# A change to a kernel

A Trainium2 kernel in Tile for eight cores. Each change is traced through the code before it is run; then its result is given, and at the end why.

## The reference

~~~python
import numpy as np
import jax
import jax.numpy as jnp
def _softmax(x, axis=-1):
    return jax.nn.softmax(x, axis=axis)
def _gelu(x):
    return jax.nn.gelu(x, approximate=True)
def _silu(x):
    return jax.nn.silu(x)
def _sigmoid(x):
    return jax.nn.sigmoid(x)
def _layernorm(x, axis=-1, eps=1e-05):
    m = jnp.mean(x, axis=axis, keepdims=True)
    v = jnp.var(x, axis=axis, keepdims=True)
    return (x - m) / jnp.sqrt(v + eps)
def _scatter_add(tgt, idx, src, axis=0):
    return tgt.at[idx].add(src)
def _segment_sum(src, seg, n):
    return jax.ops.segment_sum(src, seg, n)
kernel_name = 'mk_seq_preln_d1_jaxref_r8_e00280'
def setup_float32(seed: int=0):
    np.random.seed(seed)
    _w = jnp.asarray
    def _L0_attn_setup():
        import jax, jax.numpy as jnp
        import numpy as np
        D_MODEL = 128
        N_HEADS = 16
        D_HEAD = D_MODEL // N_HEADS
        RPE_HIDDEN = 32
        def _rpe_bias(T, w1, b1, w2, b2):
            pos = jnp.arange(T, dtype=jnp.float32)
            rel = pos[:, None] - pos[None, :]
            rel = jnp.sign(rel) * jnp.log1p(jnp.abs(rel))
            h = jax.nn.relu(rel[..., None] * w1[0] + b1)
            bias = h @ w2 + b2
            return jnp.transpose(bias, (2, 0, 1))
        key = jax.random.key(0)
        ks = jax.random.split(key, 8)
        B, T = (2, 256)
        s = lambda fan_in: 1.0 / np.sqrt(fan_in)
        return {'x': jax.random.normal(ks[0], (B, T, D_MODEL), dtype=jnp.float32), 'w_qkv': jax.random.uniform(ks[1], (D_MODEL, 3 * D_MODEL), jnp.float32, -s(D_MODEL), s(D_MODEL)), 'b_qkv': jnp.zeros((3 * D_MODEL,), jnp.float32), 'w_out': jax.random.uniform(ks[2], (D_MODEL, D_MODEL), jnp.float32, -s(D_MODEL), s(D_MODEL)), 'b_out': jnp.zeros((D_MODEL,), jnp.float32), 'w1_rpe': jax.random.uniform(ks[3], (1, RPE_HIDDEN), jnp.float32, -1.0, 1.0), 'b1_rpe': jax.random.uniform(ks[4], (RPE_HIDDEN,), jnp.float32, -1.0, 1.0), 'w2_rpe': jax.random.uniform(ks[5], (RPE_HIDDEN, N_HEADS), jnp.float32, -s(RPE_HIDDEN), s(RPE_HIDDEN)), 'b2_rpe': jnp.zeros((N_HEADS,), jnp.float32)}
    _L0_attn_in = _L0_attn_setup()
    def _L0_ffn_setup():
        import jax, jax.numpy as jnp
        import numpy as np
        TOP_K = 2
        key = jax.random.key(0)
        k0, k1, k2, k3, k4 = jax.random.split(key, 5)
        B, S, D, H, E = (4, 256, 128, 256, 8)
        x = jax.random.normal(k0, (B, S, D), dtype=jnp.float32)
        router_w = jax.random.normal(k1, (E, D), dtype=jnp.float32) * D ** (-0.5)
        w_gate = jax.random.normal(k2, (E, D, H), dtype=jnp.float32) * D ** (-0.5)
        w_up = jax.random.normal(k3, (E, D, H), dtype=jnp.float32) * D ** (-0.5)
        w_down = jax.random.normal(k4, (E, H, D), dtype=jnp.float32) * H ** (-0.5)
        return {'x': x, 'router_w': router_w, 'w_gate': w_gate, 'w_up': w_up, 'w_down': w_down}
    _L0_ffn_in = _L0_ffn_setup()
    _d = {'L0_attn_x': _L0_attn_in['x'], 'L0_attn_w_qkv': _L0_attn_in['w_qkv'], 'L0_attn_b_qkv': _L0_attn_in['b_qkv'], 'L0_attn_w_out': _L0_attn_in['w_out'], 'L0_attn_b_out': _L0_attn_in['b_out'], 'L0_attn_w1_rpe': _L0_attn_in['w1_rpe'], 'L0_attn_b1_rpe': _L0_attn_in['b1_rpe'], 'L0_attn_w2_rpe': _L0_attn_in['w2_rpe'], 'L0_attn_b2_rpe': _L0_attn_in['b2_rpe'], 'L0_ffn_router_w': _L0_ffn_in['router_w'], 'L0_ffn_w_gate': _L0_ffn_in['w_gate'], 'L0_ffn_w_up': _L0_ffn_in['w_up'], 'L0_ffn_w_down': _L0_ffn_in['w_down']}
    _x0 = _d['L0_attn_x']
    _d['L0_attn_x'] = jax.random.normal(jax.random.fold_in(jax.random.key(0), 1), (4, 1024, 128), dtype=_x0.dtype)
    del _x0
    return _d
def reference_float32(L0_attn_x, L0_attn_w_qkv, L0_attn_b_qkv, L0_attn_w_out, L0_attn_b_out, L0_attn_w1_rpe, L0_attn_b1_rpe, L0_attn_w2_rpe, L0_attn_b2_rpe, L0_ffn_router_w, L0_ffn_w_gate, L0_ffn_w_up, L0_ffn_w_down):
    def _L0_attn_ref(x, w_qkv, b_qkv, w_out, b_out, w1_rpe, b1_rpe, w2_rpe, b2_rpe):
        import jax, jax.numpy as jnp
        import numpy as np
        D_MODEL = 128
        N_HEADS = 16
        D_HEAD = D_MODEL // N_HEADS
        RPE_HIDDEN = 32
        def _rpe_bias(T, w1, b1, w2, b2):
            pos = jnp.arange(T, dtype=jnp.float32)
            rel = pos[:, None] - pos[None, :]
            rel = jnp.sign(rel) * jnp.log1p(jnp.abs(rel))
            h = jax.nn.relu(rel[..., None] * w1[0] + b1)
            bias = h @ w2 + b2
            return jnp.transpose(bias, (2, 0, 1))
        B, T, C = x.shape
        qkv = x @ w_qkv + b_qkv
        q, k, v = jnp.split(qkv, 3, axis=-1)
        def heads(t):
            return jnp.transpose(t.reshape(B, T, N_HEADS, D_HEAD), (0, 2, 1, 3))
        q, k, v = (heads(q), heads(k), heads(v))
        scores = jnp.einsum('bhtd,bhsd->bhts', q, k) / np.sqrt(D_HEAD)
        scores = scores + _rpe_bias(T, w1_rpe, b1_rpe, w2_rpe, b2_rpe)[None]
        attn = jax.nn.softmax(scores, axis=-1)
        out = jnp.einsum('bhts,bhsd->bhtd', attn, v)
        out = jnp.transpose(out, (0, 2, 1, 3)).reshape(B, T, C)
        return out @ w_out + b_out
    def _L0_ffn_ref(x, router_w, w_gate, w_up, w_down):
        import jax, jax.numpy as jnp
        import numpy as np
        TOP_K = 2
        B, S, D = x.shape
        E = router_w.shape[0]
        xt = x.reshape(-1, D)
        logits = xt @ router_w.T
        topk_vals, topk_idx = jax.lax.top_k(logits, TOP_K)
        g = jax.nn.sigmoid(topk_vals)
        g = g / (g.sum(axis=-1, keepdims=True) + 1e-10)
        out = jnp.zeros_like(xt)
        for e in range(E):
            ge = jnp.sum(jnp.where(topk_idx == e, g, jnp.zeros_like(g)), axis=-1)
            h = jax.nn.silu(xt @ w_gate[e]) * (xt @ w_up[e])
            out = out + ge[:, None] * (h @ w_down[e])
        return out.reshape(B, S, D)
    x = L0_attn_x
    x = x + _L0_attn_ref(_layernorm(x, axis=-1), L0_attn_w_qkv, L0_attn_b_qkv, L0_attn_w_out, L0_attn_b_out, L0_attn_w1_rpe, L0_attn_b1_rpe, L0_attn_w2_rpe, L0_attn_b2_rpe)
    x = x + _L0_ffn_ref(_layernorm(x, axis=-1), L0_ffn_router_w, L0_ffn_w_gate, L0_ffn_w_up, L0_ffn_w_down)
    return x
_drawn_inputs = setup_float32
def setup_float32(seed=0):
    import zlib
    import numpy as np
    out = dict(_drawn_inputs(seed))
    spreads = {'L0_attn_b_qkv': (0.0, 0.1), 'L0_attn_b_out': (0.0, 0.1), 'L0_attn_b2_rpe': (0.0, 0.8)}
    factors = {'L0_attn_b1_rpe': 5.084}
    for name, (base, spread) in spreads.items():
        noise = np.random.default_rng([zlib.crc32(name.encode()), seed]).standard_normal(out[name].shape)
        drawn = base * np.exp(spread * noise) if base else spread * noise
        out[name] = jnp.asarray(drawn.astype(out[name].dtype))
    for name, factor in factors.items():
        out[name] = (out[name] * factor).astype(out[name].dtype)
    return out
def setup_inputs():
    return {k: jnp.asarray(v).astype(jnp.bfloat16) for k, v in setup_float32(0).items()}
def reference(**inputs):
    out = reference_float32(**{k: v.astype(jnp.float32) for k, v in inputs.items()})
    return jax.tree.map(lambda v: v.astype(jnp.bfloat16), out)
~~~

## The kernel

This version passes the check below.

~~~python
import contextlib
import numpy as np
import concourse.bass as bass
from concourse import mybir
F32 = mybir.dt.float32
BF16 = mybir.dt.bfloat16
U32 = mybir.dt.uint32
ACT = mybir.ActivationFunctionType
ALU = mybir.AluOpType
ET = mybir.EngineType
H = 16
TR = 896
NW = 640
def input_shard_spec():
    return {"L0_attn_x": (("core_a", "core_b"), None, None)}
def _bf16(a):
    import ml_dtypes
    return np.asarray(a, np.float32).astype(ml_dtypes.bfloat16)
def _consts(nc):
    def grp(off):
        r = np.concatenate([np.arange(NW) + off, np.arange(NW) + 512 + off]).astype(np.float32)
        rel = (np.sign(r) * np.log1p(np.abs(r))).astype(np.float32)
        return np.repeat(rel.reshape(2, 1, NW), 32, axis=1).reshape(64, NW)
    relc = np.concatenate([grp(-511), grp(-1023), grp(1)], axis=0)
    hm = np.zeros((128, 16), np.float32)
    for h in range(H):
        hm[8 * h : 8 * h + 8, h] = 1.0 / np.sqrt(8.0)
    pack = np.concatenate(
        [np.eye(128, dtype=np.float32), hm, np.tile(np.arange(8, dtype=np.float32), (128, 1))], axis=1
    )
    return (
        nc.inline_tensor(np.ascontiguousarray(relc), name="relc"),
        nc.inline_tensor(np.ascontiguousarray(pack), name="cpack"),
        nc.inline_tensor(_bf16(np.concatenate([np.eye(128), np.eye(128)[::-1]], axis=1)), name="identb"),
    )
def _rep(ap, n):
    return bass.AP(ap.tensor, ap.offset, [[0, n]] + [list(d) for d in ap.ap])
def kernel(tc, ins, outs):
    nc = tc.nc
    out = outs[0]
    x = ins["L0_attn_x"]
    relc_d, cpack_d, identb_d = _consts(nc)
    eg_d = [nc.dram_tensor("eg0", [32, NW], BF16), nc.dram_tensor("eg1", [32, NW], BF16)]
    with contextlib.ExitStack() as es:
        cst = es.enter_context(tc.tile_pool(name="cst", bufs=1))
        wk = es.enter_context(tc.tile_pool(name="wk", bufs=3))
        pp = es.enter_context(tc.tile_pool(name="pp", bufs=8))
        pq = es.enter_context(tc.tile_pool(name="pq", bufs=4))
        ps = es.enter_context(tc.tile_pool(name="ps", bufs=2, space=bass.MemoryType.PSUM))
        pm = es.enter_context(tc.tile_pool(name="pm", bufs=2, space=bass.MemoryType.PSUM))
        po = es.enter_context(tc.tile_pool(name="po", bufs=1, space=bass.MemoryType.PSUM))
        def psS(dtype=F32):
            return ps.tile([128, 1024 if dtype == F32 else 2048], dtype, tag="S", name="S")
        def psM(dtype=F32):
            return pm.tile([128, 512 if dtype == F32 else 1024], dtype, tag="M", name="M")
        def ct(shape, dtype, name):
            return cst.tile(shape, dtype, name=name)
        relo = ct([64, NW], F32, "relo")
        relt = ct([128, NW], F32, "relt")
        xt = ct([128, 8, 128], BF16, "xt")
        pid = nc.sync.partition_id()
        half = pid % 2
        t0 = half * 512
        nc.sync.dma_start(out=xt[:, 0, :], in_=x[0, bass.ds(t0, 128), :])
        nc.sync.dma_start(
            out=xt[:, 1:4, :], in_=x[0, bass.ds(t0 + 128, 384), :].rearrange("(n p) c -> p n c", p=128)
        )
        nc.sync.dma_start(
            out=xt[:, 4:8, :], in_=x[0, bass.ds(512 - t0, 512), :].rearrange("(n p) c -> p n c", p=128)
        )
        nc.sync.dma_start(out=relt[64:128, :], in_=relc_d[bass.ds(half * 64 + 64, 64), :])
        w1c = ct([128, 1], BF16, "w1c")
        b1c = ct([128, 1], BF16, "b1c")
        w2c = ct([128, 16], BF16, "w2c")
        b2c = ct([32, 1], BF16, "b2c")
        wqkv = ct([128, 384], BF16, "wqkv")
        identbj = ct([128, 256], BF16, "identb_s")
        bqk = ct([128, 3], BF16, "bqk")
        nc.scalar.dma_start(out=relo[:], in_=relc_d[0:64, :])
        nc.scalar.dma_start(out=w1c[:], in_=_rep(ins["L0_attn_w1_rpe"].rearrange("o h -> h o"), 4))
        nc.scalar.dma_start(out=b1c[:], in_=_rep(ins["L0_attn_b1_rpe"].rearrange("(h o) -> h o", o=1), 4))
        warm = ct([1, 2], F32, "warm")
        warm2 = ct([1, 2], F32, "warm2")
        nc.vector.memset(warm[:], 0.5)
        nc.scalar.activation(out=warm2[:], in_=warm[:], func=ACT.Exp)
        nc.scalar.dma_start(out=wqkv[:], in_=ins["L0_attn_w_qkv"][:, :])
        nc.scalar.dma_start(out=identbj[:], in_=identb_d[:, :])
        nc.scalar.dma_start(out=bqk[:], in_=ins["L0_attn_b_qkv"].rearrange("(k p) -> p k", p=128))
        identb = identbj[:, 0:128]
        identj = identbj[:, 128:256]
        warmp = ct([1, 2], F32, "warmp")
        nc.gpsimd.tensor_tensor(out=warmp[:], in0=warm[:], in1=warm[:], op=ALU.pow)
        nc.gpsimd.dma_start(out=w2c[:], in_=_rep(ins["L0_attn_w2_rpe"][:, :], 4))
        nc.gpsimd.dma_start(out=b2c[:], in_=_rep(ins["L0_attn_b2_rpe"].rearrange("(h o) -> h o", o=1), 2))
        nhalf = ct([128, 8], F32, "nhalf")
        nc.vector.memset(nhalf[:], -0.5)
        ones1 = ct([1, 128], BF16, "ones1")
        nc.vector.memset(ones1[:], 1.0)
        w2b = ct([128, 2, 16], F32, "w2b")
        nc.vector.memset(w2b[:], 0.0)
        vaug = ct([128, 8, H, 9], BF16, "vaug")
        nc.vector.memset(vaug[:], 1.0)
        w1f = ct([128, 1], F32, "w1f")
        b1f = ct([128, 1], F32, "b1f")
        b2f = ct([32, 1], F32, "b2f")
        w2h = ct([128, 2, 16], BF16, "w2h")
        cpack = ct([128, 152], F32, "cpack_s")
        nc.gpsimd.dma_start(out=cpack[:], in_=cpack_d[:, :])
        identf = cpack[:, 0:128]
        hmask = cpack[:, 128:144]
        iota8 = cpack[:, 144:152]
        nc.vector.tensor_copy(out=w1f[:], in_=w1c[:])
        nc.vector.tensor_copy(out=b1f[:], in_=b1c[:])
        def rpe_weights():
            for c in range(4):
                s = slice(32 * c, 32 * c + 32)
                nc.vector.tensor_copy(out=w2b[s, c % 2, :], in_=w2c[s, :])
            nc.vector.tensor_copy(out=b2f[:], in_=b2c[:])
            nc.gpsimd.tensor_copy(out=w2h[:], in_=w2b[:])
        hid = ct([128, NW], F32, "hid")
        egs = [ct([32, NW], BF16, "egs0"), ct([32, NW], BF16, "egs1")]
        tab = [ct([128, H, TR], BF16, "tab0"), ct([128, H, TR], BF16, "tab1")]
        def bias_hid(reg, rel):
            s = slice(64 * reg, 64 * reg + 64)
            nc.scalar.activation(out=hid[s, :], in_=rel, func=ACT.Relu, scale=w1f[s, :], bias=b1f[s, :])
        def bias_mm0(f, a, b):
            for c in range(a, b):
                nc.tensor.matmul(
                    out=f[0:32, 128 * c : 128 * c + 128],
                    lhsT=w2b[0:64].rearrange("p a b -> p (a b)"),
                    rhs=hid[0:64, 128 * c : 128 * c + 128],
                    start=True,
                    stop=True,
                )
        def bias_hid1():
            s = slice(64, 128)
            nc.gpsimd.tensor_scalar(
                out=hid[s, :], in0=relt[s, :], scalar1=w1f[s, :], scalar2=b1f[s, :], op0=ALU.mult, op1=ALU.add
            )
            nc.gpsimd.tensor_scalar(out=hid[s, :], in0=hid[s, :], scalar1=0.0, scalar2=None, op0=ALU.max)
        hhi = ct([128, NW], BF16, "hhi")
        hlo = ct([128, NW], BF16, "hlo")
        def bias_split():
            s = slice(64, 128)
            nc.gpsimd.tensor_copy(out=hhi[s, :], in_=hid[s, :])
            nc.gpsimd.tensor_tensor(out=hlo[s, :], in0=hid[s, :], in1=hhi[s, :], op=ALU.subtract)
        def bias_mm_split(a, b):
            s = slice(64, 128)
            f = psM()
            for i, hh in enumerate((hhi, hlo)):
                nc.tensor.matmul(
                    out=f[0:32, 0 : b - a],
                    lhsT=w2h[s].rearrange("p a b -> p (a b)"),
                    rhs=hh[s, a:b],
                    start=(i == 0),
                    stop=(i == 1),
                )
            return f
        def bias_exp(reg, f, a=0, b=NW):
            nc.scalar.activation(out=egs[reg][:, a:b], in_=f[0:32, 0 : b - a], func=ACT.Exp, bias=b2f[:])
        def bias_out(reg):
            nc.sync.dma_start(out=eg_d[reg][:, :], in_=egs[reg][:])
        def table(reg, c0, c1, h0=0, h1=H):
            g = c0 // 512
            src = eg_d[reg][16 * g + h0 : 16 * g + h1, c0 - 512 * g : c1 - 512 * g]
            src = bass.AP(src.tensor, src.offset, [[1, 128]] + [list(d) for d in src.ap])
            nc.sync.dma_start(out=tab[reg][:, h0:h1, c0:c1], in_=src)
        st = ct([128, 8, 6], F32, "st")
        mv = ct([128, 8, 2], F32, "mv")
        ve = ct([128, 8], F32, "ve")
        rstd = ct([128, 8], F32, "rstd")
        xn = ct([128, 8, 128], BF16, "xn")
        xnT = ct([128, 1024], BF16, "xnT")
        def ln_bn(n):
            nc.vector.bn_stats(out=st[:, n, :], in_=xt[:, n, :])
            nc.vector.bn_aggr(out=mv[:, n, :], in_=st[:, n, :])
        def ln_rstd(a, b):
            nc.vector.tensor_scalar(
                out=ve[:, a:b], in0=mv[:, a:b, 1], scalar1=1e-5, scalar2=None, op0=ALU.add
            )
            nc.gpsimd.tensor_tensor(out=rstd[:, a:b], in0=ve[:, a:b], in1=nhalf[:, a:b], op=ALU.pow)
        def ln_apply(a, b):
            for n in range(a, b):
                nc.vector.tensor_scalar(
                    out=xn[:, n, :],
                    in0=xt[:, n, :],
                    scalar1=mv[:, n, 0:1],
                    scalar2=rstd[:, n : n + 1],
                    op0=ALU.subtract,
                    op1=ALU.mult,
                )
        def ln_transpose(a, b):
            tp = psM(BF16)
            for n in range(a, b):
                nc.tensor.transpose(out=tp[:, 128 * (n - a) : 128 * (n - a) + 128], in_=xn[:, n, :], identity=identj)
            return tp
        KT = ct([128, 1024], BF16, "KT")
        qT = ct([128, 512], BF16, "qT")
        qexp = ct([128, H, 4, 128], BF16, "qexp")
        bf = ct([128, 1], F32, "bf")
        def mm_k(ps_, a, b):
            nc.tensor.matmul(out=ps_, lhsT=wqkv[:, 128:256], rhs=xnT[:, 128 * a : 128 * b], start=True, stop=True)
        def mm_q(ps_, a, b):
            nc.tensor.matmul(out=ps_, lhsT=wqkv[:, 0:128], rhs=xnT[:, 128 * a : 128 * b], start=True, stop=True)
        def mm_v(ps_, a, b):
            for n in range(a, b):
                nc.tensor.matmul(
                    out=ps_[:, 128 * (n - a) : 128 * (n - a) + 128],
                    lhsT=xnT[:, 128 * n : 128 * n + 128],
                    rhs=wqkv[:, 256:384],
                    start=True,
                    stop=True,
                )
        def ev_q(ps_, a, b):
            n = b - a
            nc.scalar.activation(
                out=qT[:, 128 * a : 128 * b].rearrange("p (n c) -> p n c", n=n),
                in_=ps_.rearrange("p (n c) -> p n c", n=n)[:, :, ::-1],
                func=ACT.Identity,
                bias=bf[:],
            )
        def ev_v(ps_, a, b):
            nc.scalar.copy(
                out=vaug[:, a:b, :, 0:8].rearrange("p n h d -> p (n h) d"),
                in_=ps_.rearrange("p (m d) -> p m d", d=8),
            )
        def q_mask(h, a, b, eng=None):
            o_ = qexp[:, h, a:b, :].rearrange("p n c -> p (n c)")
            i_ = qT[:, 128 * a : 128 * b]
            if eng is nc.scalar:
                nc.scalar.activation(out=o_, in_=i_, func=ACT.Copy, scale=hmask[:, h : h + 1])
            else:
                nc.vector.tensor_scalar(out=o_, in0=i_, scalar1=hmask[:, h : h + 1], scalar2=None, op0=ALU.mult)
        O_tiles = {}
        P_tiles = {}
        pend_mul, pend_av = [], []
        n_mul = [0]
        def kb_of(kp_, k):
            return (3, 7)[kp_ // 2] - 2 * (kp_ % 2) - k
        def unit_qk(qt, kp_, k, o):
            S = psS()
            kb = kb_of(kp_, k)
            for i in range(2):
                nc.tensor.matmul(
                    out=S[:, 512 * i : 512 * i + 512],
                    lhsT=KT[:, 128 * kb : 128 * kb + 128],
                    rhs=qexp[:, 8 * o + 4 * i : 8 * o + 4 * i + 4, qt, :],
                    start=True,
                    stop=True,
                )
            return S
        def unit_exp(qt, kp_, k, o, S):
            key = (qt, kp_, o)
            if key not in P_tiles:
                P_tiles[key] = [pp.tile([128, 2, 8, 128], BF16, tag="P", name="P"), 0]
            e = P_tiles[key]
            nc.scalar.activation(out=e[0][:, k], in_=S[:], func=ACT.Exp)
            e[1] += 1
            if e[1] == 2:
                pend_mul.append((key, P_tiles.pop(key)[0]))
        def do_mul():
            key, P = pend_mul.pop(0)
            qt, kp_, o = key
            P2 = pq.tile([128, 2, 8, 128], BF16, tag="P2", name="P2")
            c0 = 128 * (qt + 2 * (kp_ % 2))
            nc.vector.tensor_tensor(
                out=P2[:],
                in0=P[:],
                in1=tab[kp_ // 2][:, 8 * o : 8 * o + 8, c0 : c0 + 256].rearrange("p h (k c) -> p k h c", k=2),
                op=ALU.mult,
            )
            pend_av.append((key, P2))
        av_count = {}
        def do_av():
            (qt, kp_, o), P2 = pend_av.pop(0)
            if qt not in O_tiles:
                O_tiles[qt] = po.tile([128, H, 9], F32, tag="O", name="O")
                av_count[qt] = 0
            O = O_tiles[qt]
            for k in range(2):
                for hh in range(8):
                    h = 8 * o + hh
                    nc.tensor.matmul(
                        out=O[:, h, :],
                        lhsT=P2[:, k, hh, :],
                        rhs=vaug[:, kb_of(kp_, k), h, :],
                        start=(av_count[qt] == 0 and k == 0 and hh == 0),
                        stop=(av_count[qt] >= 6 and k == 1),
                        skip_group_check=True,
                    )
            av_count[qt] += 1
            if av_count[qt] == 8:
                gens.append(post(qt, post_norm(qt)))
        def post_norm(qt):
            O = O_tiles.pop(qt)
            rec = wk.tile([128, H], F32, name="rec")
            nc.vector.reciprocal(out=rec[:], in_=O[:, :, 8])
            on = wk.tile([128, H, 8], BF16, name="on")
            nc.vector.tensor_tensor(
                out=on[:],
                in0=O[:, :, 0:8],
                in1=rec[:].rearrange("p (h o) -> p h o", o=1).to_broadcast([128, H, 8]),
                op=ALU.mult,
            )
            return on
        def post(qt, on):
            t1 = psM(BF16)
            nc.tensor.transpose(out=t1[:, 0:128], in_=on[:].rearrange("p h d -> p (h d)"), identity=identb)
            yield
            onT = wk.tile([128, 128], BF16, name="onT")
            nc.vector.tensor_copy(out=onT[:], in_=t1[:, 0:128])
            yield
            yp = psM()
            nc.tensor.matmul(out=yp[:, 0:128], lhsT=onT[:], rhs=wout[:], start=True, stop=False)
            nc.tensor.matmul(out=yp[:, 0:128], lhsT=ones1[:], rhs=brow2[:, 0, :], start=False, stop=False)
            nc.tensor.matmul(out=yp[:, 0:128], lhsT=ones1[:], rhs=brow2[:, 1, :], start=False, stop=True)
            yield
            x2 = wk.tile([128, 128], F32, name="x2")
            nc.vector.tensor_tensor(out=x2[:], in0=yp[:, 0:128], in1=xt[:, qt, :], op=ALU.add)
            st2 = wk.tile([128, 6], F32, name="st2")
            mv2 = wk.tile([128, 2], F32, name="mv2")
            nc.vector.bn_stats(out=st2[:], in_=x2[:])
            nc.vector.bn_aggr(out=mv2[:], in_=st2[:])
            rs2 = wk.tile([128, 1], F32, name="rs2")
            ve2 = wk.tile([128, 1], F32, name="ve2")
            nc.gpsimd.tensor_scalar(out=ve2[:], in0=mv2[:, 1:2], scalar1=1e-5, scalar2=None, op0=ALU.add)
            nc.gpsimd.tensor_tensor(out=rs2[:], in0=ve2[:], in1=nhalf[:, 0:1], op=ALU.pow)
            yield
            yield
            xn2 = wk.tile([128, 128], F32, name="xn2")
            nc.vector.tensor_scalar(
                out=xn2[:], in0=x2[:], scalar1=mv2[:, 0:1], scalar2=rs2[:], op0=ALU.subtract, op1=ALU.mult
            )
            yield
            t2 = psM()
            nc.tensor.transpose(out=t2[:, 0:128], in_=xn2[:], identity=identf)
            yield
            xTf = wk.tile([128, 128], F32, name="xTf")
            xTb = wk.tile([128, 128], BF16, name="xTb")
            nc.vector.tensor_copy(out=xTf[:], in_=t2[:, 0:128])
            nc.gpsimd.tensor_copy(out=xTb[:], in_=xTf[:])
            yield
            lp = psM()
            nc.tensor.matmul(out=lp[:, 0:8], lhsT=xTf[:], rhs=rwf[:], start=True, stop=True)
            yield
            lg = wk.tile([128, 8], F32, name="lg")
            nc.vector.tensor_copy(out=lg[:], in_=lp[:, 0:8])
            mx = wk.tile([128, 8], F32, name="mx")
            ix = wk.tile([128, 8], U32, name="ix")
            nc.vector.max(out=mx[:], in_=lg[:])
            nc.vector.max_index(out=ix[:], in_max=mx[:], in_values=lg[:])
            yield
            th2 = wk.tile([128, 2], F32, name="th2")
            nc.scalar.activation(out=th2[:], in_=mx[:, 0:2], func=ACT.Tanh, scale=0.5)
            ixf = wk.tile([128, 2], F32, name="ixf")
            nc.gpsimd.tensor_copy(out=ixf[:], in_=ix[:, 0:2])
            yield
            yield
            sg = wk.tile([128, 2], F32, name="sg")
            sm = wk.tile([128, 1], F32, name="sm")
            nc.vector.tensor_scalar(
                out=sg[:], in0=th2[:], scalar1=1.0, scalar2=2e-10, op0=ALU.add, op1=ALU.add, accum_out=sm[:]
            )
            nc.vector.reciprocal(out=sm[:], in_=sm[:])
            ve = nc.gpsimd if qt < 3 else nc.vector
            ve.tensor_scalar(out=sg[:], in0=sg[:], scalar1=sm[:], scalar2=0.5, op0=ALU.mult, op1=ALU.mult)
            e0 = wk.tile([128, 8], F32, name="e0")
            e1 = wk.tile([128, 8], F32, name="e1")
            ge = wk.tile([128, 8], BF16, name="ge")
            ve.tensor_scalar(
                out=e0[:], in0=iota8, scalar1=ixf[:, 0:1], scalar2=sg[:, 0:1], op0=ALU.is_equal, op1=ALU.mult
            )
            ve.tensor_scalar(
                out=e1[:], in0=iota8, scalar1=ixf[:, 1:2], scalar2=sg[:, 1:2], op0=ALU.is_equal, op1=ALU.mult
            )
            ve.tensor_tensor(out=ge[:], in0=e0[:], in1=e1[:], op=ALU.add)
            yield
            if qt < 3:
                yield
            yield
            xg = wk.tile([128, 8, 128], BF16, name="xg")
            gbs = []
            for half_ in range(2):
                gb = psM()
                gbs.append(gb)
                for i in range(4):
                    e = 4 * half_ + i
                    nc.tensor.matmul(
                        out=gb[:, 128 * i : 128 * i + 128],
                        lhsT=ge[:, e : e + 1].to_broadcast([128, 128]),
                        rhs=identb,
                        start=True,
                        stop=True,
                    )
            yield
            for half_ in range(2):
                nc.vector.tensor_tensor(
                    out=xg[:, 4 * half_ : 4 * half_ + 4, :],
                    in0=gbs[half_][:].rearrange("p (e t) -> p e t", e=4),
                    in1=xTb[:].rearrange("p (o t) -> p o t", o=1).to_broadcast([128, 4, 128]),
                    op=ALU.mult,
                )
            yield
            Y = po.tile([128, 128], F32, tag="Y", name="Y")
            gus, ths, hts = {}, {}, {}
            for j in range(10):
                if j - 1 in gus:
                    gu, th = gus.pop(j - 1), ths.pop(j - 1)
                    ag = wk.tile([128, 256], BF16, name="ag")
                    nc.vector.scalar_tensor_tensor(
                        out=ag[:], in0=th[:], scalar=1.0, in1=gu[:, 0:256], op0=ALU.add, op1=ALU.mult
                    )
                    hT = wk.tile([128, 2, 128], BF16, name="hT")
                    nc.vector.tensor_tensor(
                        out=hT[:].rearrange("p a t -> p (a t)"), in0=ag[:], in1=gu[:, 256:512], op=ALU.mult
                    )
                    hts[j - 1] = hT
                if j < 8:
                    gu = psM()
                    for k in range(2):
                        nc.tensor.matmul(
                            out=gu[:, 128 * k : 128 * k + 128],
                            lhsT=wg[:, j, 128 * k : 128 * k + 128],
                            rhs=xTb[:],
                            start=True,
                            stop=True,
                        )
                    for k in range(2):
                        nc.tensor.matmul(
                            out=gu[:, 256 + 128 * k : 256 + 128 * k + 128],
                            lhsT=wu[:, j, 128 * k : 128 * k + 128],
                            rhs=xg[:, j, :],
                            start=True,
                            stop=True,
                        )
                    th = wk.tile([128, 256], BF16, name="th")
                    nc.scalar.activation(out=th[:], in_=gu[:, 0:256], func=ACT.Tanh, scale=0.5)
                    gus[j], ths[j] = gu, th
                yield
                for e in list(hts) if j >= 9 else [j - 2]:
                    if e not in hts:
                        continue
                    hT = hts.pop(e)
                    for k in range(2):
                        nc.tensor.matmul(
                            out=Y[:],
                            lhsT=hT[:, k, :],
                            rhs=wd[:, e, k, :],
                            start=(e == 0 and k == 0),
                            stop=(e == 7 and k == 1),
                        )
                yield
            nc.vector.tensor_tensor(out=yall[:, qt, :], in0=Y[:], in1=x2[:], op=ALU.add)
            yield
        bias_hid(0, relo[:])
        ln_bn(0)
        ln_rstd(0, 1)
        rpe_weights()
        f0 = psS()
        bias_mm0(f0, 0, 1)
        ln_apply(0, 1)
        tpa = ln_transpose(0, 1)
        nc.vector.tensor_copy(out=xnT[:, 0:128], in_=tpa[:, 0:128])
        qa = psM()
        mm_q(qa[:, 0:128], 0, 1)
        mm_k(qa[:, 128:256], 0, 1)
        mm_v(qa[:, 256:384], 0, 1)
        bias_mm0(f0, 1, 5)
        nc.vector.tensor_copy(out=bf[:], in_=bqk[:, 0:1])
        for n in range(1, 4):
            ln_bn(n)
        ln_rstd(1, 4)
        bias_hid1()
        ev_q(qa[:, 0:128], 0, 1)
        nc.scalar.copy(out=KT[:, 0:128], in_=qa[:, 128:256])
        for h in range(8):
            q_mask(h, 0, 1, nc.scalar if h >= 5 else None)
        ev_v(qa[:, 256:384], 0, 1)
        bias_exp(0, f0)
        bias_out(0)
        table(0, 256, 512, 0, 8)
        table(0, 0, 256, 0, 8)
        u_order = []
        for qt in range(4):
            for kpp in ((1, 0), (2, 3)) if qt == 0 else ((0, 1), (2, 3)):
                for o in range(2):
                    for kp_ in kpp:
                        for k in (1, 0) if qt == 0 else (0, 1):
                            u_order.append((qt, kp_, k, o))
        wout = ct([128, 128], BF16, "wout")
        bout = ct([1, 128], BF16, "bout")
        rwb = ct([128, 8], BF16, "rwb")
        wg = ct([128, 8, 256], BF16, "wg")
        wu = ct([128, 8, 256], BF16, "wu")
        wd = ct([128, 8, 2, 128], BF16, "wd")
        brow = ct([1, 128], F32, "brow")
        brow2 = ct([1, 2, 128], BF16, "brow2")
        rwf = ct([128, 8], F32, "rwf")
        def prologue_rest():
            ln_apply(1, 4)
            tpb = ln_transpose(1, 4)
            ln_bn(4)
            ln_bn(5)
            nc.vector.tensor_copy(out=xnT[:, 128:512], in_=tpb[:, 0:384])
            kb_ = psM()
            mm_k(kb_[:, 0:384], 1, 4)
            ln_bn(6)
            nc.vector.tensor_copy(out=KT[:, 128:512], in_=kb_[:, 0:384])
            ln_bn(7)
            ln_rstd(4, 8)
            bias_split()
            yield
            vb = psM()
            mm_v(vb[:, 0:384], 1, 4)
            qb = psM()
            mm_q(qb[:, 0:384], 1, 4)
            for h in range(8, 14):
                q_mask(h, 0, 1)
            ev_q(qb[:, 0:384], 1, 4)
            yield
            for h in range(14, 16):
                q_mask(h, 0, 1)
            ln_apply(4, 8)
            ev_v(vb[:, 0:384], 1, 4)
            yield
            tpc = ln_transpose(4, 8)
            nc.vector.tensor_copy(out=xnT[:, 512:1024], in_=tpc[:, 0:512])
            f1 = bias_mm_split(0, 512)
            yield
            bias_exp(1, f1, 0, 512)
            kc = psM()
            mm_k(kc[:], 4, 8)
            nc.vector.tensor_copy(out=KT[:, 512:1024], in_=kc[:])
            f2 = bias_mm_split(512, NW)
            nc.gpsimd.dma_start(out=wout[:], in_=ins["L0_attn_w_out"][:, :])
            nc.gpsimd.dma_start(out=bout[:], in_=ins["L0_attn_b_out"].rearrange("(o c) -> o c", o=1))
            nc.gpsimd.dma_start(out=rwb[:], in_=ins["L0_ffn_router_w"].rearrange("e d -> d e"))
            yield
            bias_exp(1, f2, 512, NW)
            bias_out(1)
            table(0, 256, 512, 8, 16)
            table(0, 0, 256, 8, 16)
            table(1, 0, 256)
            table(1, 256, 512)
            for r in range(2):
                table(r, 512, 640)
            nc.sync.dma_start(out=wg[:], in_=ins["L0_ffn_w_gate"].rearrange("e d h -> d e h"))
            nc.sync.dma_start(out=wu[:], in_=ins["L0_ffn_w_up"].rearrange("e d h -> d e h"))
            nc.sync.dma_start(out=wd[:], in_=ins["L0_ffn_w_down"].rearrange("e (k p) d -> p e k d", p=128))
            for r in range(2):
                table(r, 640, 768)
            for r in range(2):
                table(r, 768, 896)
            vc = psM()
            mm_v(vc[:], 4, 8)
            for h in range(4):
                q_mask(h, 1, 2)
            yield
            ev_v(vc[:], 4, 8)
            for h in range(4, 8):
                q_mask(h, 1, 2)
            yield
            for h in range(8, 16):
                q_mask(h, 1, 2)
            yield
            for i in range(4):
                yield
            br = psM()
            nc.tensor.matmul(out=br[0:1, 0:128], lhsT=bqk[:, 2:3], rhs=wout[:], start=True, stop=False)
            nc.tensor.matmul(out=br[0:1, 0:128], lhsT=ones1[:, 0:1], rhs=bout[:], start=False, stop=True)
            nc.vector.tensor_copy(out=brow[:], in_=br[0:1, 0:128])
            nc.gpsimd.tensor_copy(out=brow2[:, 0, :], in_=brow[:])
            nc.gpsimd.tensor_tensor(out=brow2[:, 1, :], in0=brow[:], in1=brow2[:, 0, :], op=ALU.subtract)
            nc.gpsimd.tensor_copy(out=rwf[:], in_=rwb[:])
            yield
            yield
            for h in range(16):
                q_mask(h, 2, 4)
                if h % 2 == 1:
                    yield
        yall = ct([128, 4, 128], BF16, "yall")
        gens = []
        def step():
            for g_ in list(gens):
                with tc.high_priority():
                    if next(g_, 1):
                        gens.remove(g_)
        N = len(u_order)
        pro = prologue_rest()
        S_next = unit_qk(*u_order[0])
        for n in range(N):
            next(pro, None)
            unit_exp(*u_order[n], S_next)
            step()
            if n + 1 < N:
                S_next = unit_qk(*u_order[n + 1])
            if pend_mul and n >= 7 and (n < 17 or n % 2 == 0):
                do_mul()
            if len(pend_av) > (2 if n < 24 else 1):
                do_av()
            step()
        while pend_mul:
            do_mul()
            step()
        while pend_av:
            do_av()
        while gens:
            step()
        every = cst.tile([128, 8, 512], BF16, name="every")
        with tc.collective(replica_groups=[list(range(8))], shared_outs=[every[:]], sems=1) as cc:
            (recv,) = cc.sems
            inc = cc.remote_dma_broadcast_einops(
                every[:], yall[:].rearrange("p n c -> p (n c)"), remote_sem=recv, repeat="R p f -> S p R f"
            )
            cc.wait_inc(recv, inc, acquire=[every[:]])
        of = out.rearrange("b t c -> (b t) c").rearrange("(r q p) c -> p r q c", r=8, p=128)
        nc.sync.dma_start(out=of[:, 0:4], in_=every[:, 0:4, :].rearrange("p r (q c) -> p r q c", q=4))
        nc.scalar.dma_start(out=of[:, 4:8], in_=every[:, 4:8, :].rearrange("p r (q c) -> p r q c", q=4))
~~~

## The check

Each version is built for the chip and then run in the instruction-level simulator with its race detector on. The run must end, and the outputs must be finite and agree with the reference within bounds. A version can fail by a data race, a semaphore race, a deadlock, NaN or inf, wrong values, a read of memory that it has not written, or a refusal by the build. The simulator fills memory that was never written with NaN and refuses most reads of bytes that still belong to an earlier tile. Tile gives a tile its slot at its first write; tiles of one tag take their slots in the order in which the code first writes them, while other ready work may be reordered; a deadlock over slots is found when the kernel is built. The race detector takes semaphore waits and drains, with what follows from them, as order. Queue order serves between TensorE's matmuls and transposes, except in the row-tile case below; on another engine it does not order a compute instruction's write after an earlier compute instruction's read, whatever the distance. It also counts as data races, when nothing orders them, two engines on one PSUM bank and 32-partition quadrant, reads included; two matmuls from different row tiles of one tiling mode into one bank and quadrant; and two Pool instructions in which different Q7 cores both read or both write the same 16 partitions, the cores being counted from each operand's start partition. A wait on an engine's compute instruction covers its earlier compute instructions. Most reads of SBUF or PSUM bytes last written under another tensor's name are refused, padding included.

## Change 1, to the kernel above

~~~diff
--- before.py
+++ after.py
@@ -46,8 +46,8 @@
         wk = es.enter_context(tc.tile_pool(name="wk", bufs=3))
         pp = es.enter_context(tc.tile_pool(name="pp", bufs=8))
         pq = es.enter_context(tc.tile_pool(name="pq", bufs=4))
-        ps = es.enter_context(tc.tile_pool(name="ps", bufs=2, space=bass.MemoryType.PSUM))
-        pm = es.enter_context(tc.tile_pool(name="pm", bufs=2, space=bass.MemoryType.PSUM))
+        ps = es.enter_context(tc.tile_pool(name="ps", bufs=3, space=bass.MemoryType.PSUM))
+        pm = es.enter_context(tc.tile_pool(name="pm", bufs=1, space=bass.MemoryType.PSUM))
         po = es.enter_context(tc.tile_pool(name="po", bufs=1, space=bass.MemoryType.PSUM))
         def psS(dtype=F32):
             return ps.tile([128, 1024 if dtype == F32 else 2048], dtype, tag="S", name="S")
@@ -290,8 +290,11 @@
                     )
             av_count[qt] += 1
             if av_count[qt] == 8:
-                gens.append(post(qt, post_norm(qt)))
-        def post_norm(qt):
+                head(qt)
+        x2s = ct([128, 4, 128], F32, "x2s")
+        xTb = ct([128, 4, 128], BF16, "xTb")
+        xg = ct([128, 8, 4, 128], BF16, "xg")
+        def head(qt):
             O = O_tiles.pop(qt)
             rec = wk.tile([128, H], F32, name="rec")
             nc.vector.reciprocal(out=rec[:], in_=O[:, :, 8])
@@ -302,60 +305,45 @@
                 in1=rec[:].rearrange("p (h o) -> p h o", o=1).to_broadcast([128, H, 8]),
                 op=ALU.mult,
             )
-            return on
-        def post(qt, on):
             t1 = psM(BF16)
             nc.tensor.transpose(out=t1[:, 0:128], in_=on[:].rearrange("p h d -> p (h d)"), identity=identb)
-            yield
             onT = wk.tile([128, 128], BF16, name="onT")
             nc.vector.tensor_copy(out=onT[:], in_=t1[:, 0:128])
-            yield
             yp = psM()
             nc.tensor.matmul(out=yp[:, 0:128], lhsT=onT[:], rhs=wout[:], start=True, stop=False)
             nc.tensor.matmul(out=yp[:, 0:128], lhsT=ones1[:], rhs=brow2[:, 0, :], start=False, stop=False)
             nc.tensor.matmul(out=yp[:, 0:128], lhsT=ones1[:], rhs=brow2[:, 1, :], start=False, stop=True)
-            yield
-            x2 = wk.tile([128, 128], F32, name="x2")
-            nc.vector.tensor_tensor(out=x2[:], in0=yp[:, 0:128], in1=xt[:, qt, :], op=ALU.add)
+            x2 = x2s[:, qt, :]
+            nc.vector.tensor_tensor(out=x2, in0=yp[:, 0:128], in1=xt[:, qt, :], op=ALU.add)
             st2 = wk.tile([128, 6], F32, name="st2")
             mv2 = wk.tile([128, 2], F32, name="mv2")
-            nc.vector.bn_stats(out=st2[:], in_=x2[:])
+            nc.vector.bn_stats(out=st2[:], in_=x2)
             nc.vector.bn_aggr(out=mv2[:], in_=st2[:])
             rs2 = wk.tile([128, 1], F32, name="rs2")
             ve2 = wk.tile([128, 1], F32, name="ve2")
-            nc.gpsimd.tensor_scalar(out=ve2[:], in0=mv2[:, 1:2], scalar1=1e-5, scalar2=None, op0=ALU.add)
+            nc.vector.tensor_scalar(out=ve2[:], in0=mv2[:, 1:2], scalar1=1e-5, scalar2=None, op0=ALU.add)
             nc.gpsimd.tensor_tensor(out=rs2[:], in0=ve2[:], in1=nhalf[:, 0:1], op=ALU.pow)
-            yield
-            yield
             xn2 = wk.tile([128, 128], F32, name="xn2")
             nc.vector.tensor_scalar(
-                out=xn2[:], in0=x2[:], scalar1=mv2[:, 0:1], scalar2=rs2[:], op0=ALU.subtract, op1=ALU.mult
-            )
-            yield
+                out=xn2[:], in0=x2, scalar1=mv2[:, 0:1], scalar2=rs2[:], op0=ALU.subtract, op1=ALU.mult
+            )
             t2 = psM()
             nc.tensor.transpose(out=t2[:, 0:128], in_=xn2[:], identity=identf)
-            yield
             xTf = wk.tile([128, 128], F32, name="xTf")
-            xTb = wk.tile([128, 128], BF16, name="xTb")
             nc.vector.tensor_copy(out=xTf[:], in_=t2[:, 0:128])
-            nc.gpsimd.tensor_copy(out=xTb[:], in_=xTf[:])
-            yield
+            nc.gpsimd.tensor_copy(out=xTb[:, qt, :], in_=xTf[:])
             lp = psM()
             nc.tensor.matmul(out=lp[:, 0:8], lhsT=xTf[:], rhs=rwf[:], start=True, stop=True)
-            yield
             lg = wk.tile([128, 8], F32, name="lg")
             nc.vector.tensor_copy(out=lg[:], in_=lp[:, 0:8])
             mx = wk.tile([128, 8], F32, name="mx")
             ix = wk.tile([128, 8], U32, name="ix")
             nc.vector.max(out=mx[:], in_=lg[:])
             nc.vector.max_index(out=ix[:], in_max=mx[:], in_values=lg[:])
-            yield
             th2 = wk.tile([128, 2], F32, name="th2")
             nc.scalar.activation(out=th2[:], in_=mx[:, 0:2], func=ACT.Tanh, scale=0.5)
             ixf = wk.tile([128, 2], F32, name="ixf")
             nc.gpsimd.tensor_copy(out=ixf[:], in_=ix[:, 0:2])
-            yield
-            yield
             sg = wk.tile([128, 2], F32, name="sg")
             sm = wk.tile([128, 1], F32, name="sm")
             nc.vector.tensor_scalar(
@@ -363,7 +351,7 @@
             )
             nc.vector.reciprocal(out=sm[:], in_=sm[:])
             ve = nc.gpsimd if qt < 3 else nc.vector
-            ve.tensor_scalar(out=sg[:], in0=sg[:], scalar1=sm[:], scalar2=0.5, op0=ALU.mult, op1=ALU.mult)
+            ve.tensor_scalar(out=sg[:], in0=sg[:], scalar1=sm[:], scalar2=None, op0=ALU.mult)
             e0 = wk.tile([128, 8], F32, name="e0")
             e1 = wk.tile([128, 8], F32, name="e1")
             ge = wk.tile([128, 8], BF16, name="ge")
@@ -374,15 +362,8 @@
                 out=e1[:], in0=iota8, scalar1=ixf[:, 1:2], scalar2=sg[:, 1:2], op0=ALU.is_equal, op1=ALU.mult
             )
             ve.tensor_tensor(out=ge[:], in0=e0[:], in1=e1[:], op=ALU.add)
-            yield
-            if qt < 3:
-                yield
-            yield
-            xg = wk.tile([128, 8, 128], BF16, name="xg")
-            gbs = []
             for half_ in range(2):
                 gb = psM()
-                gbs.append(gb)
                 for i in range(4):
                     e = 4 * half_ + i
                     nc.tensor.matmul(
@@ -392,66 +373,56 @@
                         start=True,
                         stop=True,
                     )
-            yield
-            for half_ in range(2):
                 nc.vector.tensor_tensor(
-                    out=xg[:, 4 * half_ : 4 * half_ + 4, :],
-                    in0=gbs[half_][:].rearrange("p (e t) -> p e t", e=4),
-                    in1=xTb[:].rearrange("p (o t) -> p o t", o=1).to_broadcast([128, 4, 128]),
+                    out=xg[:, 4 * half_ : 4 * half_ + 4, qt, :],
+                    in0=gb[:].rearrange("p (e t) -> p e t", e=4),
+                    in1=xTb[:, qt : qt + 1, :].to_broadcast([128, 4, 128]),
                     op=ALU.mult,
                 )
-            yield
-            Y = po.tile([128, 128], F32, tag="Y", name="Y")
-            gus, ths, hts = {}, {}, {}
-            for j in range(10):
-                if j - 1 in gus:
-                    gu, th = gus.pop(j - 1), ths.pop(j - 1)
-                    ag = wk.tile([128, 256], BF16, name="ag")
-                    nc.vector.scalar_tensor_tensor(
-                        out=ag[:], in0=th[:], scalar=1.0, in1=gu[:, 0:256], op0=ALU.add, op1=ALU.mult
-                    )
-                    hT = wk.tile([128, 2, 128], BF16, name="hT")
-                    nc.vector.tensor_tensor(
-                        out=hT[:].rearrange("p a t -> p (a t)"), in0=ag[:], in1=gu[:, 256:512], op=ALU.mult
-                    )
-                    hts[j - 1] = hT
-                if j < 8:
-                    gu = psM()
-                    for k in range(2):
+        def ffn(q0, q1, Y):
+            nt = q1 - q0
+            steps = [(e, k) for e in range(8) for k in range(2)]
+            per = 1 if nt > 2 else 4 // nt
+            cnt = 0
+            for i in range(0, 16, per):
+                gu = psS()
+                w = 128 * nt
+                for m in range(2):
+                    for jj in range(per):
+                        e, k = steps[i + jj]
+                        rhs = xTb[:, q0:q1, :] if m == 0 else xg[:, e, q0:q1, :]
                         nc.tensor.matmul(
-                            out=gu[:, 128 * k : 128 * k + 128],
-                            lhsT=wg[:, j, 128 * k : 128 * k + 128],
-                            rhs=xTb[:],
+                            out=gu[:, 512 * m + w * jj : 512 * m + w * jj + w],
+                            lhsT=(wg, wu)[m][:, e, 128 * k : 128 * k + 128],
+                            rhs=rhs.rearrange("p n t -> p (n t)"),
                             start=True,
                             stop=True,
                         )
-                    for k in range(2):
+                th = pq.tile([128, 512], BF16, tag="th", name="th")
+                nc.scalar.activation(out=th[:, 0 : w * per], in_=gu[:, 0 : w * per], func=ACT.Silu)
+                hT = pq.tile([128, 512], BF16, tag="hT", name="hT")
+                nc.vector.tensor_tensor(
+                    out=hT[:, 0 : w * per], in0=th[:, 0 : w * per], in1=gu[:, 512 : 512 + w * per], op=ALU.mult
+                )
+                for jj in range(per):
+                    e, k = steps[i + jj]
+                    for n in range(nt):
+                        c = w * jj + 128 * n
                         nc.tensor.matmul(
-                            out=gu[:, 256 + 128 * k : 256 + 128 * k + 128],
-                            lhsT=wu[:, j, 128 * k : 128 * k + 128],
-                            rhs=xg[:, j, :],
-                            start=True,
-                            stop=True,
+                            out=Y[:, 128 * n : 128 * n + 128],
+                            lhsT=hT[:, c : c + 128],
+                            rhs=wd[:, e, k, :],
+                            start=(cnt == 0),
+                            stop=(i + jj == 15),
+                            skip_group_check=True,
                         )
-                    th = wk.tile([128, 256], BF16, name="th")
-                    nc.scalar.activation(out=th[:], in_=gu[:, 0:256], func=ACT.Tanh, scale=0.5)
-                    gus[j], ths[j] = gu, th
-                yield
-                for e in list(hts) if j >= 9 else [j - 2]:
-                    if e not in hts:
-                        continue
-                    hT = hts.pop(e)
-                    for k in range(2):
-                        nc.tensor.matmul(
-                            out=Y[:],
-                            lhsT=hT[:, k, :],
-                            rhs=wd[:, e, k, :],
-                            start=(e == 0 and k == 0),
-                            stop=(e == 7 and k == 1),
-                        )
-                yield
-            nc.vector.tensor_tensor(out=yall[:, qt, :], in0=Y[:], in1=x2[:], op=ALU.add)
-            yield
+                        cnt += 1
+            nc.vector.tensor_tensor(
+                out=yall[:, q0:q1, :],
+                in0=Y[:, 0 : 128 * nt].rearrange("p (n c) -> p n c", n=nt),
+                in1=x2s[:, q0:q1, :],
+                op=ALU.add,
+            )
         bias_hid(0, relo[:])
         ln_bn(0)
         ln_rstd(0, 1)
@@ -579,33 +550,22 @@
                 if h % 2 == 1:
                     yield
         yall = ct([128, 4, 128], BF16, "yall")
-        gens = []
-        def step():
-            for g_ in list(gens):
-                with tc.high_priority():
-                    if next(g_, 1):
-                        gens.remove(g_)
         N = len(u_order)
         pro = prologue_rest()
         S_next = unit_qk(*u_order[0])
         for n in range(N):
             next(pro, None)
             unit_exp(*u_order[n], S_next)
-            step()
             if n + 1 < N:
                 S_next = unit_qk(*u_order[n + 1])
-            if pend_mul and n >= 7 and (n < 17 or n % 2 == 0):
+            while pend_mul:
                 do_mul()
-            if len(pend_av) > (2 if n < 24 else 1):
+            while pend_av:
                 do_av()
-            step()
-        while pend_mul:
-            do_mul()
-            step()
-        while pend_av:
-            do_av()
-        while gens:
-            step()
+        Y = po.tile([128, 512], F32, tag="O", name="Y")
+        ffn(0, 3, Y)
+        Y3 = psM()
+        ffn(3, 4, Y3)
         every = cst.tile([128, 8, 512], BF16, name="every")
         with tc.collective(replica_groups=[list(range(8))], shared_outs=[every[:]], sems=1) as cc:
             (recv,) = cc.sems
~~~

### Trace

1. Hunks in order.
 - `ps` goes to 3 bufs and `pm` to 1 (PSUM tags S, M).
 - `gens.append(post(...))` becomes `head(qt)`; `x2s`, `xTb` and `xg` become constants of the `cst` pool.
 - The generator body becomes straight-line code. `ve2` moves to the vector engine, and the 0.5 factor on `sg` goes.
 - The gate product writes `xg[:, ..., qt, :]` from one `gb` at a time.
 - The per-token-tile FFN becomes `ffn(q0, q1, Y)`, with `gu` in tag S, Silu, and `th`/`hT` in `pq`.
 - The main loop loses `step()` and the `n >= 7` gate and drains `pend_mul` and `pend_av` every trip. `Y` takes tag O, and `Y3` takes tag M.

2. PSUM space. An S tile is 4 KiB, or 2 banks, so 3 bufs take 6. M takes 1 bank. Tag O holds `[128,16,9]` F32 (576 B) and `[128,512]` F32 (2048 B), so 1 bank. The total is 8 of 8, and tag Y is gone. It fits exactly.

3. SBUF. Added are `x2s` 2 KiB, `xTb` 1 KiB, `xg` 8 KiB, and `th` and `hT` at 4 × 1 KiB each, 8 KiB. Removed are the `wk` copies of `xg` (3 × 2 KiB), `x2`, `xTb`, `ag`, `hT` and others. Growth is small.

4. Does one M slot close a cycle? Most M tiles are read out before the next is written: `tpa` by the `xnT` copy, `qa` by `ev_v`, `tpb`, `kb_`, `tpc`, then `f1` by `bias_exp(1, f1, 0, 512)`, and so on. The exception is `vb`: `mm_v(vb)` then `qb = psM()` and `mm_q(qb)`, while `ev_v(vb[:, 0:384], 1, 4)` comes a yield later. `qb`'s first write therefore waits for `ev_v(vb)`. That instruction needs `mm_v(vb)`, plus any earlier reader of `vaug[:, 1:4]`. It does not need `qb`, whose product goes to `qT` for token tiles 1 to 3. In strict program order on the scalar engine, `ev_q(qb)` would stand before `ev_v(vb)`, but ready work may be reordered, so the dependency graph itself has no cycle here. The reader of `vaug` remains to be checked in step 6.

5. The main loop, first trips. `u_order` for qt 0 has kpp (1, 0) and k order (1, 0): u0 = (0,1,1,0), u1 = (0,1,0,0), u2 = (0,0,1,0), u3 = (0,0,0,0). Trip n=0: `next(pro)` runs up to `bias_split()`; `unit_exp(u0)` makes `e[1]` 1. Trip n=1: `next(pro)` runs `mm_v(vb)`, `mm_q(qb)`, `q_mask` 8 to 13 and `ev_q`, then yields. `unit_exp(u1)` makes `e[1]` 2 and appends to `pend_mul`. `while pend_mul: do_mul()` reads `tab[0][:, 0:8, 256:512]`, written by `table(0, 256, 512, 0, 8)` before the loop. Then `while pend_av: do_av()` runs in this same trip.

6. What does `do_av` read at n=1? The operand is `rhs=vaug[:, kb_of(kp_, k), h, :]`. With kp_=1, `kb_of` gives 3 − 2 − k, which is 1 for k=0 and 0 for k=1. Block 0 was written by `ev_v(qa[:, 256:384], 0, 1)` before the loop. Block 1 is written by `ev_v(vb[:, 0:384], 1, 4)`, which stands after the second `yield`, so it is issued by the third `next(pro)`, at n=2. The only earlier writer of `vaug[:, 1]` in code order is `nc.vector.memset(vaug[:], 1.0)`.
 Tile derives dependencies from program order, so the read follows the memset, and `ev_v` becomes a write after that read. The matmuls for qt 0, heads 0 to 7, key block 1 thus use V = 1.0 in all 8 columns. The bytes are written, finite and under their own name; there is no race. The old gate `n >= 7` put the first product after n=2, and it has been removed.

7. Does this reader make a cycle with step 4? The chain is `qb` → `ev_v(vb)` → `do_av` at n=1 → `P2` → exps of u0 and u1 → their `unit_qk`, needing `KT[:, 0:256]` and `qexp` heads 0 to 7 of tile 0. `KT[:, 128:512]` comes from `kb_`, ahead of `vb`. The S tiles u0 and u1 take the two slots that `f0` leaves. Nothing in the chain needs `qb`, so it ends.

8. Other early reads. At n=3, `do_av` reads blocks 3 and 2, written at n=2. At n=5, `do_mul` for o=1 reads `tab[0]` heads 8 to 15, whose `table` calls are in the sixth `next(pro)`, at the start of n=5. At n=9, kp_=2 reads blocks 7 and 6; `ev_v(vc[:], 4, 8)` is issued at n=6, and `tab[1]` at n=5. `head(0)` runs at n=15; `brow2` and `rwf` are written at n=12. `qexp` of tile 1 is complete at n=7, before u16 is issued at n=15. Only n=1 is early.

9. `head` numerics: `(th + 1) / sum` is the normalised sigmoid gate. The old 0.5 compensated for `(th + 1) * gate`, which is twice silu; with `ACT.Silu` its removal is consistent. Scale is right.

10. `ffn(0, 3, Y)`: per=1, w=384, columns 0:384 and 512:896 stay in one bank each. In `Y`, only cnt=0 has start. The Trainium skill's PSUM page says that `first_mm` clears the bank's bits and a later matmul overwrites where its bit is clear, so columns 128:384 begin correctly. `ffn(3, 4, Y3)`: per=4, w=128, i = 0, 4, 8, 12; the stop at i+jj=15 is the last. `Y` takes tag O after `head(3)` has read the last O; its slot frees.

11. Size of the error. For each core, the first 128 of its 512 rows are affected in half of the heads: a key block holding on average about an eighth of the weight contributes 1.0 in place of values of spread near 0.6. Through `wout` this shifts those rows by several hundredths or more, then goes through layernorm into top-2 routing, where choices can flip. The bounds are not printed, so a small chance of slipping under them remains.

12. Weighing: the stale `vaug[:, 1]` read at n=1 is certain on every schedule and gives finite wrong numbers. The single M slot is the only candidate for an earlier failure at build, and its dependencies end without a cycle. Forecast: the build completes, and the outputs differ from the reference.

Verdict before the run: it gives wrong values (chance of passing: 10 in 100).

### Result

The version gave wrong values.

~~~text
AssertionError: relative error 4.174760e-02 > 2e-2
assert 0.0417475980282543 < 0.02
~~~

## Trying a fix

Step 6 found it: the n=1 `do_av` reads `vaug[:, 1]` before `ev_v(vb[:, 0:384], 1, 4)`, giving the relative error 4.174760e-02 against 2e-2. Evacuating `vb` inside the n=1 prologue segment supplies the values and keeps the new per-trip drain, which restoring `n >= 7` would undo.

~~~diff
--- before.py
+++ after.py
@@ -484,4 +484,5 @@
             vb = psM()
             mm_v(vb[:, 0:384], 1, 4)
+            ev_v(vb[:, 0:384], 1, 4)
             qb = psM()
             mm_q(qb[:, 0:384], 1, 4)
@@ -493,5 +494,4 @@
                 q_mask(h, 0, 1)
             ln_apply(4, 8)
-            ev_v(vb[:, 0:384], 1, 4)
             yield
             tpc = ln_transpose(4, 8)
~~~

The second `next(pro)` now issues `ev_v(vb)` before the n=1 `do_av`, so that read depends on the real V. `mm_v(vb)` needs only `xnT` and `wqkv`, and `qb` takes the one M slot after `vb` is read, so no cycle or extra space arises. Later reads of `vaug`, `tab`, `KT` and `qexp` follow their writes in code order. The remaining risk is a second numerical slip in `head` or `ffn` hidden by the first; their gate scale and columns agree with the reference. Chance of passing: 89 in 100.

The patched version passed the check.

The run confirms the cure: n=1 AV now waits for V in block 1; the patched version was not run on a chip. It adds no needless order, as `qb` already waited for `ev_v(vb)` over the M slot, and gives up no part of the change. "`mm_v(vb)` needs only `xnT` and `wqkv`" is false: it also needs that slot, which the `KT[:, 128:512]` copy out of `kb_` frees.

## Why change 1 failed

The rule that decides the case is that Tile takes a dependency from the order in which the code writes the accesses of a tile. A read written before its intended producer is tied to the earlier writer, here the memset, and the producer then waits for the read.

Before the change, `n >= 7` and `len(pend_av) > 2` together protected these lines and put the first `do_av` at n=9. A chip would compute the same wrong sums, since the ordered program itself is wrong (not run).

The trace in hindsight. The forecast of wrong values was right, and steps 6 and 8 decided it: the first places the read a trip too early, and the second finds the other reads in time, as the pass with one move bears out.

The failing run ended with values, which settles steps 4 and 7: one M slot did not deadlock. The patched version keeps that single slot.

Step 11 rested on an estimate, since the bound was not printed before the run; the message then gave it.

To carry over. When a change drops the delay before a consumer in a loop fed by a generator, list for each early trip which buffer blocks it reads and the trip in which each is written. An initial memset turns a too-early read into finite wrong values.
